# Pipelining the expert tile loop one tile deeper and overlapping the combine phase's chunks, with a split final chunk

A Trainium2 kernel in raw Bass, reviewed for correctness before it was run.

## The reference

~~~python
import numpy as np
import jax
import jax.numpy as jnp
def _softmax(x, axis=-1):
    return jax.nn.softmax(x, axis=axis)
def _gelu(x):
    return jax.nn.gelu(x, approximate=True)
def _silu(x):
    return jax.nn.silu(x)
def _sigmoid(x):
    return jax.nn.sigmoid(x)
def _layernorm(x, axis=-1, eps=1e-05):
    m = jnp.mean(x, axis=axis, keepdims=True)
    v = jnp.var(x, axis=axis, keepdims=True)
    return (x - m) / jnp.sqrt(v + eps)
def _scatter_add(tgt, idx, src, axis=0):
    return tgt.at[idx].add(src)
def _segment_sum(src, seg, n):
    return jax.ops.segment_sum(src, seg, n)
kernel_name = 'mk_adj_ffn_d1_adj_r2_215cf8'
def setup_inputs(seed: int=0):
    np.random.seed(seed)
    _w = jnp.asarray
    def _rec_inputs():
        import jax
        import jax.numpy as jnp
        _gk = jax.random.key(seed)
        x = -0.0002928 + 1 * jax.random.normal(jax.random.fold_in(_gk, 1), (64, 128, 128), jnp.float32)
        _a = jax.random.bernoulli(jax.random.fold_in(_gk, 2), 0.0625, (64, 128, 128))
        _a = jnp.logical_or(_a, jnp.swapaxes(_a, -1, -2))
        _a = jnp.logical_or(_a, jnp.eye(128, dtype=bool))
        adj = _a.astype(jnp.int32)
        return (x, adj)
    x, adj = _rec_inputs()
    def _L0_gnn_setup():
        import jax, jax.numpy as jnp
        import numpy as np
        NEG_INF = -1000000000.0
        LEAKY_SLOPE = 0.2
        key = jax.random.key(seed)
        k1, k2, k3, k4 = jax.random.split(key, 4)
        B, N, D_in, D_out = (8, 1024, 128, 128)
        x = jax.random.normal(k1, (B, N, D_in), dtype=jnp.float32)
        adj_matrix = jax.random.randint(k2, (B, N, N), 0, 2, dtype=jnp.int32)
        W = jax.random.normal(k3, (D_out, D_in), dtype=jnp.float32) / np.sqrt(D_in)
        a = jax.random.normal(k4, (1, 2 * D_out), dtype=jnp.float32) / np.sqrt(2 * D_out)
        return {'x': x, 'adj_matrix': adj_matrix, 'W': W, 'a': a}
    _L0_gnn_all = _L0_gnn_setup()
    _L0_gnn_in = {k: v for k, v in _L0_gnn_all.items() if k in ('W', 'a')}
    del _L0_gnn_all
    def _L0_ffn_setup():
        import jax, jax.numpy as jnp
        import numpy as np
        B, S, H, F, E, K = (8, 2048, 128, 256, 16, 2)
        EPS = 1e-05
        key = jax.random.key(seed)
        ks = jax.random.split(key, 9)
        sc = 0.02
        return {'x': jax.random.normal(ks[0], (B, S, H), dtype=jnp.float32), 'gate_w': jax.random.normal(ks[1], (H, E), dtype=jnp.float32) * sc, 'gate_b': jnp.zeros((E,), dtype=jnp.float32), 'w1': jax.random.normal(ks[2], (E, H, F), dtype=jnp.float32) * sc, 'b1': jnp.zeros((E, F), dtype=jnp.float32), 'w2': jax.random.normal(ks[3], (E, F, H), dtype=jnp.float32) * sc, 'b2': jnp.zeros((E, H), dtype=jnp.float32), 'gamma': jnp.ones((H,), dtype=jnp.float32), 'beta': jnp.zeros((H,), dtype=jnp.float32)}
    _L0_ffn_all = _L0_ffn_setup()
    _L0_ffn_in = {k: v for k, v in _L0_ffn_all.items() if k in ('gate_w', 'gate_b', 'w1', 'b1', 'w2', 'b2', 'gamma', 'beta')}
    del _L0_ffn_all
    return {'x': x, 'adj': adj, 'L0_gnn_W': _L0_gnn_in['W'], 'L0_gnn_a': _L0_gnn_in['a'], 'L0_ffn_gate_w': _L0_ffn_in['gate_w'], 'L0_ffn_gate_b': _L0_ffn_in['gate_b'], 'L0_ffn_w1': _L0_ffn_in['w1'], 'L0_ffn_b1': _L0_ffn_in['b1'], 'L0_ffn_w2': _L0_ffn_in['w2'], 'L0_ffn_b2': _L0_ffn_in['b2'], 'L0_ffn_gamma': _L0_ffn_in['gamma'], 'L0_ffn_beta': _L0_ffn_in['beta']}
def reference(x, adj, L0_gnn_W, L0_gnn_a, L0_ffn_gate_w, L0_ffn_gate_b, L0_ffn_w1, L0_ffn_b1, L0_ffn_w2, L0_ffn_b2, L0_ffn_gamma, L0_ffn_beta):
    import jax
    import jax.numpy as jnp
    def _L0_gnn_ref(x, adj_matrix, W, a):
        import jax, jax.numpy as jnp
        import numpy as np
        NEG_INF = -1000000000.0
        LEAKY_SLOPE = 0.2
        h = jnp.einsum('bnd,od->bno', x, W)
        D = h.shape[-1]
        a_left, a_right = (a[0, :D], a[0, D:])
        e = (h @ a_left)[:, :, None] + (h @ a_right)[:, None, :]
        e = jnp.where(e > 0, e, LEAKY_SLOPE * e)
        e = jnp.where(adj_matrix == 0, NEG_INF, e)
        alpha = jax.nn.softmax(e, axis=-1)
        return jnp.einsum('bij,bjd->bid', alpha, h)
    def _L0_ffn_ref(x, gate_w, gate_b, w1, b1, w2, b2, gamma, beta):
        import jax, jax.numpy as jnp
        import numpy as np
        B, S, H, F, E, K = (8, 2048, 128, 256, 16, 2)
        EPS = 1e-05
        gate_logits = x @ gate_w + gate_b
        topk_vals, topk_idx = jax.lax.top_k(gate_logits, K)
        topk_w = jax.nn.softmax(topk_vals, axis=-1)
        h = jax.nn.relu(jnp.einsum('bsh,ehf->bsef', x, w1) + b1)
        expert_out = jnp.einsum('bsef,efh->bseh', h, w2) + b2
        sel = jnp.take_along_axis(expert_out, topk_idx[:, :, :, None], axis=2)
        moe = jnp.sum(topk_w[..., None] * sel, axis=2)
        y = x + moe
        mu = jnp.mean(y, axis=-1, keepdims=True)
        var = jnp.var(y, axis=-1, keepdims=True)
        return (y - mu) / jnp.sqrt(var + EPS) * gamma + beta
    x = x + _L0_gnn_ref(_layernorm(x, axis=-1), adj, L0_gnn_W, L0_gnn_a)
    x = x + _L0_ffn_ref(_layernorm(x, axis=-1), L0_ffn_gate_w, L0_ffn_gate_b, L0_ffn_w1, L0_ffn_b1, L0_ffn_w2, L0_ffn_b2, L0_ffn_gamma, L0_ffn_beta)
    return x
_drawn_inputs = setup_inputs
def setup_inputs(seed=0):
    import zlib
    import numpy as np
    out = dict(_drawn_inputs(seed))
    spreads = {'L0_ffn_gate_b': (0.0, 0.1),
     'L0_ffn_b1': (0.0, 0.8),
     'L0_ffn_b2': (0.0, 0.1),
     'L0_ffn_gamma': (1.0, 0.2),
     'L0_ffn_beta': (0.0, 0.1)}
    factors = {'L0_ffn_w1': 3.696, 'L0_ffn_w2': 2.906}
    for name, (base, spread) in spreads.items():
        noise = np.random.default_rng([zlib.crc32(name.encode()), seed]).standard_normal(out[name].shape)
        drawn = base * np.exp(spread * noise) if base else spread * noise
        out[name] = jnp.asarray(drawn.astype(out[name].dtype))
    for name, factor in factors.items():
        out[name] = (out[name] * factor).astype(out[name].dtype)
    return out
~~~

## The kernel before

This version passed the check below.

Parts that the change does not touch are left out, as marked.

~~~python
from contextlib import ExitStack
import concourse.bass as bass
from concourse import mybir
F32 = mybir.dt.float32
BF16 = mybir.dt.bfloat16
I32 = mybir.dt.int32
U32 = mybir.dt.uint32
ALU = mybir.AluOpType
ACT = mybir.ActivationFunctionType
X = mybir.AxisListType.X
P = 128
G, N, D = 64, 128, 128
E, F, K = 16, 256, 2
FH = F // P
CH = 8
NC = G // CH
ROUNDS = NC // 2
GR = 4
TOK = G * N
T = 2 * P
RW = D + 4
REGION = TOK + T
TILES = 80
SPARE = TILES - TOK * K // T
RING = 4
TROUNDS = TILES // RING
NOWHERE = 1 << 20
SLOPE = 0.2
EPS = 1e-5
FAR = -1e30
WB = F + FH
# ... lines 32 to 49 left out
def build(nc, x, adj, W, a, gate_w, gate_b, w1, b1, w2, b2, gamma, beta, out):
    xs_buf = nc.dram_tensor("expert_rows", (E * REGION + SPARE * T, RW), F32, kind="Internal").ap()
    y_buf = nc.dram_tensor("results", (TOK * K, D), F32, kind="Internal").ap()
    u_buf = nc.dram_tensor("u_rows", (NC, P, CH * D), F32, kind="Internal").ap()
# ... lines 54 to 58 left out
    with ExitStack() as ctx:
        def sb(name, shape, dt=F32):
            return ctx.enter_context(nc.sbuf_tensor(name, shape, dt))
        def sem(name):
            return ctx.enter_context(nc.semaphore(name))
        def sems(names):
            return [sem(n) for n in names.split()]
        bank = [ctx.enter_context(nc.psum_tensor(f"bank{i}", [P, 512], F32)) for i in range(8)]
# ... lines 67 to 78 left out
        FILL = 2
# ... lines 80 to 82 left out
        WT = sb("WT", [P, D])
# ... lines 84 to 138 left out
        rows = [sb(f"rows{i}", [P, 2, RW]) for i in range(RING)]
        place = [sb(f"place{i}", [P, 2], U32) for i in range(RING)]
        y_sb = [sb(f"y_sb{i}", [P, 2, D]) for i in range(RING)]
        rowsT = [sb(f"rowsT{i}", [P, T]) for i in range(2)]
        w1t = [sb(f"w1t{i}", [P, WB]) for i in range(2)]
        hid = [[sb(f"hid{i}_{j}", [P, T]) for j in range(FH)] for i in range(2)]
        yt = [mem[:].rearrange("p (k w) -> p k w", k=CH) for mem in (xs_mem, adj_mem)]
        wt = [sb(f"wt{i}", [P, K * CH]) for i in range(2)]
        (small_in, loaded, ones_set, ident_set, consts, vec_done, pool_done, prep_done, prep_copied,
         pool_turns) = sems(
            "small_in loaded ones_set ident_set consts vec_done pool_done prep_done prep_copied "
            "pool_turns")
        x_in = sems("x_in0 x_in1")
        adj_in = sems("adj_in0 adj_in1")
        (moments1, guess1, scale1, xT_done, xT_ready, h_done, h_ready, mask_ready, z_done,
         y_ready, max_ready, exp_ready, pT_done, pT_ready, pv_done, x1_done, moments2, guess2,
         u_ready, u2_ready, uT_done, uT_ready, gate_done, both_ready, rank_done, gap_ready,
         odds_ready, pos_ready, seen_ready) = sems(
            "moments1 guess1 scale1 xT_done xT_ready h_done h_ready mask_ready z_done "
            "y_ready max_ready exp_ready pT_done pT_ready pv_done x1_done moments2 guess2 "
            "u_ready u2_ready uT_done uT_ready gate_done both_ready rank_done gap_ready "
            "odds_ready pos_ready seen_ready")
        xn_ready = sems("xn_ready0 xn_ready1")
        ln_done = sems("ln_done0 ln_done1")
        x1_kept = sems("x1_kept0 x1_kept1")
        u_out = sems("u_out0 u_out1")
        sent = sems("sent0 sent1")
        emptied = sems("emptied0 emptied1")
        (count_done, tiles_ready, cum_done, tab_ready, tab_done, tables_ready,
         tails_ready) = sems(
            "count_done tiles_ready cum_done tab_ready tab_done tables_ready tails_ready")
        rows_in = [sem(f"rows_in{i}") for i in range(RING)]
        y_sent = [sem(f"y_sent{i}") for i in range(RING)]
        (rowsT_done, rowsT_ready, place_ready, w1_ready, hid_done, hid_ready, y_done,
         y_added) = sems("rowsT_done rowsT_ready place_ready w1_ready hid_done hid_ready y_done y_added")
        c_weights, c_second, c_moments, c_guess, c_scale, c_normed, c_scaled, out_ready, beta_added = sems(
            "c_weights c_second c_moments c_guess c_scale c_normed c_scaled out_ready beta_added")
        c_in = sems("c_in0 c_in1")
        out_done = sems("out_done0 out_done1")
        SMALL, LOADS, POOL_CONSTS, FILLS = 4, 7, 13, SPARE * 2 // FILL
        block = ctx.enter_context(nc.Block())
        def empty_tails(eng, half):
            with eng.Fori(half * (E // 2), (half + 1) * (E // 2)) as e:
                start = eng.value_load(tail_i[0:1, bass.ds(e, 1)], min_val=0, max_val=E * REGION - T)
                eng.dma_start(xs_buf[bass.ds(start, T), :].rearrange("(p k) w -> p k w", k=2), empty[:]).then_inc(emptied[half], 16)
        @block.sync
        def _(sp):
            def load_chunk(c, par):
                sp.dma_start(xs[par][:], x_v[c]).then_inc(x_in[par], 16)
                sp.dma_start(adj_sb[par][:], adj_v[c]).then_inc(adj_in[par], 16)
            with nc.allow_non_contiguous_dma(reason="vectors with one element to a partition"):
                sp.dma_start(xs[0][:], x_v[0]).then_inc(x_in[0], 16)
# ... lines 191 to 197 left out
                sp.dma_start(w1_v[:, :, 0:F], w1.rearrange("e h f -> h e f")).then_inc(loaded, 16)
                for j in range(FH):
                    sp.dma_start(w1_v[:, :, F + j], b1[:, j * P:(j + 1) * P].rearrange("e p -> p e")).then_inc(loaded, 16)
                sp.dma_start(w2_sb[:].rearrange("p (e j d) -> p e j d", e=E, j=FH),
                             w2.rearrange("e (j p) d -> p e j d", p=P)).then_inc(loaded, 16)
                sp.dma_start(b2_sb[:].rearrange("p e d -> p (e d)"),
                             b2.rearrange("(o e) d -> o (e d)", o=1).to_broadcast([P, E * D])).then_inc(loaded, 16)
                sp.dma_start(gamma_sb[:], gamma.rearrange("(o d) -> o d", o=1).to_broadcast([P, D])).then_inc(loaded, 16)
                sp.dma_start(beta_sb[:], beta.rearrange("(o d) -> o d", o=1).to_broadcast([P, D])).then_inc(loaded, 16)
            sp.wait_ge(pool_done, POOL_CONSTS)
# ... lines 208 to 210 left out
            def store_u(c, par):
                sp.wait_ge(u_ready, 2 * c + 2)
                sp.dma_start(u_v[c], u[par][0][:, :, 0:D]).then_inc(u_out[par], 16)
            def attention_io(r, first, last):
                for par in range(2):
                    c = 2 * r + par
                    if not first or par == 1:
                        store_u(c - 1, 1 - par)
                    sp.wait_ge(x1_done, 2 * c + 2)
                    sp.dma_start(x1_all[:, bass.ds(c * CH, CH), :], x1[par][:]).then_inc(x1_kept[par], 16)
                    if not last:
                        load_chunk(c + 2, par)
            rounds(sp, ROUNDS, attention_io)
            store_u(NC - 1, 1)
            sp.wait_ge(tails_ready, 1)
            empty_tails(sp, 0)
            sp.wait_ge(tables_ready, 1)
            for half in range(2):
                sp.wait_ge(emptied[half], 16 * (E // 2 + (FILLS if half == 0 else 0)))
            for par in range(2):
                sp.wait_ge(sent[par], ROUNDS * CH * K * 16)
            def load_rows(i, q):
                row = sp.value_load(tab_i[1:2, bass.ds(i, 1)], min_val=0, max_val=E * REGION + (SPARE - 1) * T)
                sp.dma_start(rows[q][:], xs_buf[bass.ds(row, T), :].rearrange("(p k) w -> p k w", k=2)).then_inc(rows_in[q], 16)
            for q in range(RING):
                load_rows(q, q)
            with sp.Fori(0, TROUNDS - 1) as r:
                for q in range(RING):
                    i = RING * r + q
                    sp.wait_ge(rowsT_done, i + 1)
                    sp.wait_ge(place_ready, i + 1)
                    load_rows(i + RING, q)
            def load_results(c, par):
                sp.dma_start(yt[par][:], y_v[c]).then_inc(c_in[par], 16)
                sp.dma_start(u[par][0][:, :, 0:D], u_v[c]).then_inc(c_in[par], 16)
            def store(c, par):
                sp.wait_ge(out_ready, c + 1)
                sp.dma_start(out_v[c], xn[par][:]).then_inc(out_done[par], 16)
            for q in range(RING):
                sp.wait_ge(y_sent[q], 32 * TROUNDS)
            for par in range(2):
                sp.wait_ge(u_out[par], 16 * ROUNDS)
                load_results(par, par)
            def combine_io(r, first, last):
                for par in range(2):
                    c = 2 * r + par
                    if not last:
                        sp.wait_ge(c_moments, c + 1)
                        load_results(c + 2, par)
                    if not first or par == 1:
                        store(c - 1, 1 - par)
            rounds(sp, ROUNDS, combine_io)
            store(NC - 1, 1)
            for par in range(2):
                sp.wait_ge(out_done[par], 16 * ROUNDS)
        @block.vector
        def _(dve):
            v = nc.vector
            S = Steps(dve, vec_done)
            def bc(ap, shape):
                return ap.to_broadcast(shape)
            def mean_and_var(w):
                m = nrm[w]
                me, qe, mo, qo = (stat[w][:, :, i] for i in (1, 2, 4, 5))
                s = [S.did(v.tensor_tensor(m[:, 2, :], me, mo, ALU.subtract)),
                     S.did(v.tensor_tensor(m[:, 3, :], qe, qo, ALU.add)),
                     S.did(v.tensor_tensor(m[:, 1, :], me, mo, ALU.add))]
                S.wait(s[0])
                S.did(v.scalar_tensor_tensor(out=m[:, 4, :], in0=m[:, 2, :], scalar=0.25, in1=m[:, 2, :],
                                             op0=ALU.mult, op1=ALU.mult))
                S.wait(s[1])
                S.did(v.tensor_scalar(m[:, 5, :], m[:, 3, :], 1.0 / D, EPS, ALU.mult, ALU.add))
                S.wait(s[2])
                s = S.did(v.tensor_scalar(m[:, 0, :], m[:, 1, :], 0.5, None, ALU.mult))
                S.wait(s - 1)
                return v.tensor_tensor(m[:, 6, :], m[:, 4, :], m[:, 5, :], ALU.add)
            def rstd(w):
                m = nrm[w]
                S.wait(S.did(v.tensor_tensor(m[:, 1, :], m[:, 7, :], m[:, 7, :], ALU.mult)))
                S.wait(S.did(v.tensor_tensor(m[:, 2, :], m[:, 1, :], m[:, 6, :], ALU.mult)))
                S.wait(S.did(v.tensor_scalar(m[:, 3, :], m[:, 2, :], -0.5, 1.5, ALU.mult, ALU.add)))
                S.wait(S.did(v.tensor_tensor(m[:, 9, :], m[:, 3, :], m[:, 7, :], ALU.mult)))
            def offset(w):
                return v.scalar_tensor_tensor(out=nrm[w][:, 10, :], in0=nrm[w][:, 0, :], scalar=-1.0,
                                              in1=nrm[w][:, 9, :], op0=ALU.mult, op1=ALU.mult)
            def make_mask(c, par, r):
                dve.wait_ge(adj_in[par], 16 * (r + 1))
                for g in range(2):
                    v.tensor_scalar(mask[g][:], adj_sb[par][:, g * GR:(g + 1) * GR, :].rearrange("p k n -> p (k n)"),
                                    0.0, FAR, ALU.is_equal, ALU.mult).then_inc(mask_ready, 1)
            def norm_first_group(par):
                for k in range(GR):
# ... lines 303 to 317 left out
            dve.wait_ge(prep_done, 2)
            v.tensor_copy(v_rep[:], bc(ps_h[:, 0:2].unsqueeze(2), [P, 2, P])).then_inc(prep_copied, 1)
            dve.wait_ge(guess1, 1)
            rstd(0)
# ... lines 322 to 326 left out
            def pick(src, at, dst, fill):
# ... lines 328 to 339 left out
                S.wait(s)
                S.wait(S.did(v.tensor_tensor(dst, cand[:], bc(top[:, at + 1, :].unsqueeze(2), [P, CH, E]), ALU.is_equal)))
            def gate(c, par, fill):
                dve.wait_ge(gate_done, c + 1)
# ... lines 344 to 348 left out
                pick(l2, 2, oh[:, 1], fill)
                v.tensor_tensor(both_b[:], oh[:, 0], oh[:, 1], ALU.add).then_inc(both_ready, 1)
                v.tensor_tensor(top[:, 4, :], top[:, 2, :], top[:, 0, :], ALU.subtract).then_inc(gap_ready, 1)
                dve.wait_ge(both_ready, c + 1)
                s = S.did(v.tensor_reduce(seen_new[:], both_b[:].rearrange("p k e -> p e k"), X, ALU.add))
                dve.wait_ge(odds_ready, c + 1)
                S.wait(S.did(v.tensor_scalar(top[:, 6, :], top[:, 5, :], 1.0, None, ALU.add)))
                s = S.did(v.reciprocal(top[:, 7, :], top[:, 6, :]))
                dve.wait_ge(rank_done, c + 1)
# ... lines 358 to 367 left out
                with nc.allow_low_precision(reason="one whole number and zeros, added in float32"):
                    v.tensor_reduce(pos[par][:], picked[:].rearrange("p j k e -> p (j k) e"), X, ALU.add).then_inc(pos_ready, 1)
                S.wait(s2)
                v.tensor_copy(seen_b[:], seen[:]).then_inc(seen_ready, 1)
            def norm_u(c, par, r):
                wait(dve, sent[par], CH * K * 16 * r)
                wait(dve, u_out[par], 16 * r)
                for j in range(K):
                    d = u[par][j][:, :, D].bitcast(I32)
# ... lines 377 to 425 left out
            start = [0, 0]
            def attention(r, first, last):
                if not first and not last:
                    S.base, S.n = start[0] + (r - 1) * PER_ROUND, 0
# ... lines 430 to 437 left out
            PER_ROUND = 126
# ... lines 439 to 442 left out
            dve.wait_ge(count_done, 1)
            v.tensor_tensor(tail_i[:], ps_gate[:, 0:E], region[:], ALU.add).then_inc(tails_ready, 1)
            S.wait(S.did(v.tensor_scalar(tiles_i[:], ps_h[0:E, 0:P], 1.0 / T, (T - 1) / (2.0 * T), ALU.mult, ALU.add)))
            v.tensor_copy(tiles_b[:], tiles_i[:]).then_inc(tiles_ready, 1)
            dve.wait_ge(cum_done, 1)
            S.wait(S.did(v.tensor_copy(cums[:], ps_h[:, 0:3 * E])))
            S.did(v.tensor_scalar(skip[:], cums[:, 2 * E:], -1.0, float(REGION // T), ALU.mult, ALU.add))
            S.wait(S.did(v.tensor_tensor(tab_cmp[:], bc(iota_t[:], [P, E]), cums[:, 0:E], ALU.is_ge)))
            S.did(v.tensor_tensor(tab_mul[:], tab_cmp[:], skip[:], ALU.mult))
            s = S.did(v.tensor_reduce(tab[:, 2:3], tab_cmp[:], X, ALU.add))
            S.wait(s - 1)
            S.did(v.tensor_reduce(tab[:, 3:4], tab_mul[:], X, ALU.add))
            S.wait(s)
            S.did(v.tensor_scalar(tab[:, 0:1], tab[:, 2:3], float(E - 1), None, ALU.min))
            S.wait(s + 1)
            S.wait(S.did(v.tensor_tensor(tab[:, 4:5], tab[:, 3:4], iota_t[:], ALU.add)))
            v.tensor_scalar(tab[:, 1:2], tab[:, 4:5], float(T), None, ALU.mult).then_inc(tab_ready, 1)
            dve.wait_ge(tab_done, 1)
            v.tensor_copy(tab_i[:], ps_h[0:2, 0:P]).then_inc(tables_ready, 1)
            dve.wait_ge(tables_ready, 1)
            def expert_of(i):
                return dve.value_load(tab_i[0:1, bass.ds(i, 1)], min_val=0, max_val=E - 1)
            def tile_weights(i, q):
                e = expert_of(i)
                wait(dve, hid_ready, FH * (i - 1))
                v.tensor_scalar(w1t[q % 2][:], w1_sb[:, bass.ds(e * WB, WB)], 1.0, None, ALU.mult).then_inc(w1_ready, 1)
            def tiles(r, first, last):
                for q in range(RING):
                    i = RING * r + q
                    if not (last and q == RING - 1):
                        tile_weights(i + 1, q + 1)
                    e = expert_of(i)
                    wait(dve, y_sent[q], 32 * r)
                    dve.wait_ge(rows_in[q], 16 * (r + 1))
                    v.tensor_copy(place[q][:], rows[q][:, :, D].bitcast(U32)).then_inc(place_ready, 1)
                    dve.wait_ge(y_done, i + 1)
                    v.tensor_tensor(y_sb[q][:], ps_y[q % 2][:, 0:T].rearrange("p (k d) -> p k d", k=2),
                                    bc(b2_sb[:, bass.ds(e, 1), :], [P, 2, D]), ALU.add).then_inc(y_added, 1)
            tile_weights(0, 0)
            for par in range(2):
                dve.wait_ge(x1_kept[par], 16 * ROUNDS)
            v.tensor_tensor(x1_all[:], x1_all[:], bc(beta_sb[:].unsqueeze(1), [P, NC * CH, D]), ALU.add).then_inc(beta_added, 1)
            rounds(dve, TROUNDS, tiles)
            S.base, S.n = S.base + S.n, 0
            def combine(r, first, last):
                if not first and not last:
                    S.base, S.n = start[0] + (r - 1) * C_ROUND, 0
                if last:
                    S.base, S.n = start[0] + (ROUNDS - 2) * C_ROUND, 0
                for par in range(2):
                    c = 2 * r + par
                    v.tensor_copy(wt[par][:], wt_all[:, bass.ds(c * (K * CH), K * CH)]).then_inc(c_weights, 1)
                    dve.wait_ge(c_weights, c + 1)
                    dve.wait_ge(c_in[par], 32 * (r + 1))
                    acc = u[par][1][:, :, 0:D]
                    for k in range(CH):
                        s = S.did(v.scalar_tensor_tensor(out=acc[:, k, :], in0=yt[par][:, k, 0:D],
                                                         scalar=wt[par][:, k:k + 1], in1=u[par][0][:, k, 0:D],
                                                         op0=ALU.mult, op1=ALU.add))
                    dve.wait_ge(c_second, c + 1)
                    for g in range(2):
                        S.wait(s - GR * (1 - g))
                        half = slice(g * GR, (g + 1) * GR)
                        S.did(v.tensor_tensor(acc[:, half, :], acc[:, half, :], yt[par][:, half, D:2 * D], ALU.add))
                    for k in range(CH):
                        S.wait(s + 1 + k // GR)
                        S.did(v.bn_stats(stat[1][:, k, :], acc[:, k, :]))
                    S.wait(S.n)
                    mean_and_var(1).then_inc(c_moments, 1)
                    dve.wait_ge(c_guess, c + 1)
                    rstd(1)
                    offset(1).then_inc(c_scale, 1)
                if first:
                    start[0] = S.base + S.n
                elif not last:
                    assert S.n == C_ROUND, S.n
            C_ROUND = 2 * (CH + 2 + CH + 6 + 4)
            rounds(dve, ROUNDS, combine)
        @block.scalar
        def _(act):
            s = nc.scalar
            def guess_of(w, n, done):
                s.activation(nrm[w][:, 8, :], nrm[w][:, 6, :], ACT.Ln).then_inc(ln_done[w], 1)
                act.wait_ge(ln_done[w], n)
                s.activation(nrm[w][:, 7, :], nrm[w][:, 8, :], ACT.Exp, scale=-0.5).then_inc(done, 1)
            def norm_rows(dst, src, w, ks):
                for k in ks:
                    ins = s.activation(dst[:, k, :], src[:, k, 0:D], ACT.Identity, bias=nrm[w][:, 10, k:k + 1],
                                       scale=nrm[w][:, 9, k:k + 1])
                return ins
            def norm_second_group(c, par):
                act.wait_ge(scale1, c + 1)
                norm_rows(xn[par], xs[par], 0, range(GR, CH)).then_inc(xn_ready[1], 1)
            def guess_first(c):
                act.wait_ge(moments1, c + 1)
                guess_of(0, c + 1, guess1)
            def turned(c):
                for g in range(2):
                    act.wait_ge(xT_done, 2 * c + g + 1)
                    s.activation(xT[g][:], ps_xT[:], ACT.Copy).then_inc(xT_ready, 1)
            def scored(c):
                for g in range(2):
                    act.wait_ge(z_done, 2 * c + g + 1)
                    s.activation(z02[g][:], ps_z[g][:], ACT.Copy, scale=SLOPE).then_inc(y_ready, 1)
            def projected(c, par):
                for g in range(2):
                    act.wait_ge(h_done, 2 * c + g + 1)
                    s.activation(h_sb[par][g][:], ps_h[:], ACT.Copy).then_inc(h_ready, 1)
            def u_turned(c, g):
                act.wait_ge(uT_done, 2 * c + g + 1)
                s.activation(uT[g][:], ps_uT[:], ACT.Copy).then_inc(uT_ready, 1)
            def u_copied(c, par):
                act.wait_ge(u_ready, 2 * c + 2)
                s.activation(u[par][1][:, :, 0:D], u[par][0][:, :, 0:D], ACT.Copy).then_inc(u2_ready, 1)
            def odds(c):
                act.wait_ge(gap_ready, c + 1)
                s.activation(top[:, 5, :], top[:, 4, :], ACT.Exp).then_inc(odds_ready, 1)
            def chunk(c, par, prev, ahead):
                for g in range(2):
                    act.wait_ge(max_ready, 2 * c + g + 1)
                    for k in range(GR):
                        ins = s.activation(prob[g][:, k, :], score[g][:, k, :], ACT.Exp, bias=negmax[g][:, k:k + 1],
                                           accum_out=sums[g][:, k:k + 1])
                    ins.then_inc(exp_ready, 1)
                for g in range(2):
                    act.wait_ge(pT_done, 2 * c + g + 1)
                    s.activation(pT[g][:], ps_pT[:], ACT.Copy).then_inc(pT_ready, 1)
                    if prev:
# ... lines 571 to 581 left out
                if ahead:
                    projected(c + 1, 1 - par)
                act.wait_ge(moments2, c + 1)
                guess_of(1, c + 1, guess2)
            s.preload_act_table_set("natural_log_exp_and_others")
# ... lines 587 to 589 left out
            scored(0)
            projected(0, 0)
            def attention(r, first, last):
                for par in range(2):
                    chunk(2 * r + par, par, not first or par == 1, not last or par == 0)
            rounds(act, ROUNDS, attention)
            for g in range(2):
                u_turned(NC - 1, g)
            u_copied(NC - 1, 1)
            odds(NC - 1)
            act.wait_ge(tails_ready, 1)
            empty_tails(act, 1)
            def evacuate(i, q):
                act.wait_ge(rowsT_done, i + 1)
                s.activation(rowsT[q % 2][:], ps_rT[q % 2][:, 0:T], ACT.Copy).then_inc(rowsT_ready, 1)
            def tiles(r, first, last):
                for q in range(RING):
                    i = RING * r + q
                    for j in range(FH):
                        act.wait_ge(hid_done, FH * i + j + 1)
                        s.activation(hid[q % 2][j][:], ps_hid[j][:, 0:T], ACT.Relu,
                                     bias=w1t[q % 2][:, F + j:F + j + 1]).then_inc(hid_ready, 1)
                    if not (last and q == RING - 1):
                        evacuate(i + 1, q + 1)
            evacuate(0, 0)
            rounds(act, TROUNDS, tiles)
            def weigh_second(c, par, r):
                act.wait_ge(c_in[par], 32 * (r + 1))
                act.wait_ge(c_weights, c + 1)
                for k in range(CH):
                    second = yt[par][:, k, D:2 * D]
                    ins = s.activation(second, second, ACT.Copy, scale=wt[par][:, CH + k:CH + k + 1])
                ins.then_inc(c_second, 1)
            def combine(r, first, last):
                for par in range(2):
                    c = 2 * r + par
                    act.wait_ge(c_moments, c + 1)
                    guess_of(1, NC + c + 1, c_guess)
                    if not last or par == 0:
                        weigh_second(c + 1, 1 - par, r + par)
                    wait(act, out_done[par], 16 * r)
                    act.wait_ge(c_scale, c + 1)
                    norm_rows(xn[par], u[par][1], 1, range(CH)).then_inc(c_normed, 1)
            weigh_second(0, 0, 0)
            rounds(act, ROUNDS, combine)
        @block.tensor
        def _(pe):
            t = nc.tensor
            def mm(out_, lhsT, rhs, start=True, stop=True):
                return t.matmul(out_, lhsT, rhs, start=start, stop=stop)
            pe.wait_ge(ident_set, 1)
            pe.wait_ge(small_in, 16 * SMALL)
            t.transpose(ps_h[:, 0:D], W_sb[:], ident[:]).then_inc(prep_done, 1)
            pe.wait_ge(prep_copied, 1)
            mm(ps_h[:, 0:2], W_sb[:], a_sb[:]).then_inc(prep_done, 1)
            pe.wait_ge(prep_copied, 2)
            pe.wait_ge(consts, 1)
            pe.wait_ge(pool_done, POOL_CONSTS)
            def turn_x(c, par, g):
# ... lines 649 to 652 left out
                for k in range(GR):
                    ins = t.transpose(ps_xT[:, k * N:(k + 1) * N], xn[par][:, g * GR + k, :], ident[:])
                ins.then_inc(xT_done, 1)
            def scores(c, g):
                n = 2 * c + g
                pe.wait_ge(xT_ready, n + 1)
                pe.wait_ge(mask_ready, n + 1)
                mm(ps_z[g][:], v_rep[:, 1, :], xT[g][:], True, False)
                for k in range(GR):
                    mm(ps_z[g][:, k * N:(k + 1) * N], xT[g][:, k * N:(k + 1) * N], v_rep[:, 0, :], False, False)
                mm(ps_z[g][:], ident_b[:], mask[g][:], False, True).then_inc(z_done, 1)
            def project(c, g):
                wait(pe, h_ready, 2 * c + g)
# ... lines 666 to 699 left out
            def ranks(c):
# ... lines 701 to 707 left out
                mm(ps_gate[:, w:2 * w], ones_b[:], seen_b[:].unsqueeze(1).to_broadcast([P, CH, E]),
                   False, True).then_inc(rank_done, 1)
            def attention(r, first, last):
                for par in range(2):
                    c = 2 * r + par
# ... lines 713 to 736 left out
            for g in range(2):
                project(0, g)
            rounds(pe, ROUNDS, attention)
            for g in range(2):
                turn_u(NC - 1, 1, g, 2 * NC)
            logits(NC - 1)
            ranks(NC - 1)
            pe.wait_ge(seen_ready, NC)
            mm(ps_gate[:, 0:E], ones_b[:], seen_b[:])
            mm(ps_h[0:E, 0:P], seen_b[:], ones_b[:]).then_inc(count_done, 1)
            pe.wait_ge(tiles_ready, 1)
            mm(ps_h[:, 0:3 * E], tiles_b[:], cum48[:]).then_inc(cum_done, 1)
            pe.wait_ge(tab_ready, 1)
            t.transpose(ps_h[0:2, 0:P], tab[:, 0:2], ident[:]).then_inc(tab_done, 1)
            pe.wait_ge(tables_ready, 1)
            def turn_rows(i, q, r):
                pe.wait_ge(rows_in[q % RING], 16 * (r + 1))
                wait(pe, rowsT_ready, i - 1)
                for k in range(2):
                    ins = t.transpose(ps_rT[q % 2][:, k * P:(k + 1) * P], rows[q % RING][:, k, 0:D], ident[:])
                ins.then_inc(rowsT_done, 1)
            def tiles(r, first, last):
                for q in range(RING):
                    i = RING * r + q
                    pe.wait_ge(rowsT_ready, i + 1)
                    pe.wait_ge(w1_ready, i + 1)
                    wait(pe, hid_ready, FH * i)
                    for j in range(FH):
                        mm(ps_hid[j][:, 0:T], w1t[q % 2][:, j * P:(j + 1) * P], rowsT[q % 2][:]).then_inc(hid_done, 1)
                    if not (last and q == RING - 1):
                        turn_rows(i + 1, q + 1, r + (q + 1) // RING)
                    e = pe.value_load(tab_i[0:1, bass.ds(i, 1)], min_val=0, max_val=E - 1)
                    wait(pe, y_added, i - 1)
                    for j in range(FH):
                        pe.wait_ge(hid_ready, FH * i + j + 1)
                        for k in range(2):
                            ins = mm(ps_y[q % 2][:, k * D:(k + 1) * D], hid[q % 2][j][:, k * P:(k + 1) * P],
                                     w2_sb[:, bass.ds(e * (FH * D) + j * D, D)], j + k == 0, j + k == FH)
                    ins.then_inc(y_done, 1)
            turn_rows(0, 0, 0)
            rounds(pe, TROUNDS, tiles)
        @block.gpsimd
        def _(pool):
            p = nc.gpsimd
            S = Steps(pool, pool_done)
            S.wait(S.did(p.memset(ident[:], 1.0)))
            p.affine_select(ident[:], ident[:], pattern=[[-1, P]], compare_op=ALU.is_equal, fill=0.0, base=0,
                            channel_multiplier=1).then_inc(ident_set, 1)
            S.did(p.memset(cum48[:], 1.0))
            for par in range(2):
                for j in range(K):
                    p.memset(u[par][j][:, :, D:RW], 0.0)
            p.memset(empty[:], 0.0)
            S.wait(S.did(p.memset(before_b[:], 1.0)))
            S.did(p.affine_select(before_b[:], before_b[:], pattern=[[1, P]], compare_op=ALU.is_gt, fill=0.0, base=0,
                                  channel_multiplier=-1))
# ... lines 793 to 802 left out
            S.did(ins)
            S.did(p.iota(empty[:, :, D].bitcast(I32), pattern=[[0, FILL]], base=NOWHERE, channel_multiplier=0))
            S.did(p.memset(empty[:, :, D + 1:], 0.0))
            def send(r, first, last):
                for par in range(2):
                    pool.wait_ge(pos_ready, 2 * r + par + 1)
                    pool.wait_ge(u2_ready, 2 * r + par + 1)
                    pool.sem_inc(pool_turns, 1)
                    for j in range(K):
                        for k in range(CH):
                            p.indirect_dma_start(xs_buf, bass.IndirectOffsetOnAxis(ap=pos[par][:, j * CH + k:j * CH + k + 1], axis=0),
                                                 u[par][j][:, k, :], None).then_inc(sent[par], 16)
            rounds(pool, ROUNDS, send)
            def send_results(r, first, last):
                for q in range(RING):
                    pool.wait_ge(y_added, RING * r + q + 1)
                    pool.sem_inc(pool_turns, 1)
                    for k in range(2):
                        p.indirect_dma_start(y_buf, bass.IndirectOffsetOnAxis(ap=place[q][:, k:k + 1], axis=0),
                                             y_sb[q][:, k, :], None, bounds_check=TOK * K - 1,
                                             oob_is_err=False).then_inc(y_sent[q], 16)
            rounds(pool, TROUNDS, send_results)
            pool.wait_ge(beta_added, 1)
            def combine(r, first, last):
                for par in range(2):
                    c = 2 * r + par
                    pool.wait_ge(c_normed, c + 1)
                    p.tensor_tensor(xn[par][:], xn[par][:], gamma_sb[:].unsqueeze(1).to_broadcast([P, CH, D]),
                                    ALU.mult).then_inc(c_scaled, 1)
                    pool.wait_ge(c_scaled, c + 1)
                    pool.sem_inc(pool_turns, 1)
                    p.tensor_tensor(xn[par][:], xn[par][:], x1_all[:, bass.ds(c * CH, CH), :], ALU.add).then_inc(out_ready, 1)
            rounds(pool, ROUNDS, combine)
_INS = ["x", "adj", "L0_gnn_W", "L0_gnn_a", "L0_ffn_gate_w", "L0_ffn_gate_b", "L0_ffn_w1", "L0_ffn_b1", "L0_ffn_w2",
        "L0_ffn_b2", "L0_ffn_gamma", "L0_ffn_beta"]
def kernel(**inputs):
    import numpy as _np
    import concourse.bacc as _bacc
    from concourse import mybir as _mybir
    from concourse.bass_utils import run_bass_kernel_spmd as _run
    nc = _bacc.Bacc("TRN2", target_bir_lowering=False, num_devices=1)
    arrays, args = {}, []
    for name in _INS:
        arr = _np.ascontiguousarray(inputs[name])
        arrays[f"in_{name}"] = arr
        args.append(nc.dram_tensor(f"in_{name}", arr.shape, _mybir.dt.from_np(arr.dtype), kind="ExternalInput").ap())
    out = nc.dram_tensor("out_0", (G, N, D), _mybir.dt.float32, kind="ExternalOutput").ap()
# ... lines 850 to 853 left out
~~~

## The change

The expert loop is skewed so that TensorE computes the first layer of tile i+1 and turns the rows of tile i+2 before the second layer of tile i, with ScalarE running one tile ahead. GpSimd sends results two tiles per wake-up. In the combine phase the stored u rows are fetched before the expert results are all in, and VectorE does the first weighted add of the next chunk while ScalarE computes the current chunk's rstd guess. The last chunk is normalised, scaled and stored in two halves, with VectorE doing GpSimd's share to shorten the tail.

~~~diff
--- before.py
+++ after.py
@@ -170,10 +170,10 @@
         rows_in = [sem(f"rows_in{i}") for i in range(RING)]
         y_sent = [sem(f"y_sent{i}") for i in range(RING)]
         (rowsT_done, rowsT_ready, place_ready, w1_ready, hid_done, hid_ready, y_done,
          y_added) = sems("rowsT_done rowsT_ready place_ready w1_ready hid_done hid_ready y_done y_added")
-        c_weights, c_second, c_moments, c_guess, c_scale, c_normed, c_scaled, out_ready, beta_added = sems(
-            "c_weights c_second c_moments c_guess c_scale c_normed c_scaled out_ready beta_added")
+        c_first, last_ready, c_weights, c_second, c_moments, c_guess, c_scale, c_normed, c_scaled, out_ready, beta_added = sems(
+            "c_first last_ready c_weights c_second c_moments c_guess c_scale c_normed c_scaled out_ready beta_added")
         c_in = sems("c_in0 c_in1")
         out_done = sems("out_done0 out_done1")
         SMALL, LOADS, POOL_CONSTS, FILLS = 4, 7, 13, SPARE * 2 // FILL
         block = ctx.enter_context(nc.Block())
@@ -241,29 +241,36 @@
                     sp.wait_ge(place_ready, i + 1)
                     load_rows(i + RING, q)
             def load_results(c, par):
                 sp.dma_start(yt[par][:], y_v[c]).then_inc(c_in[par], 16)
+            def load_u(c, par):
                 sp.dma_start(u[par][0][:, :, 0:D], u_v[c]).then_inc(c_in[par], 16)
             def store(c, par):
                 sp.wait_ge(out_ready, c + 1)
                 sp.dma_start(out_v[c], xn[par][:]).then_inc(out_done[par], 16)
+            for par in range(2):
+                sp.wait_ge(u_out[par], 16 * ROUNDS)
+                load_u(par, par)
             for q in range(RING):
                 sp.wait_ge(y_sent[q], 32 * TROUNDS)
             for par in range(2):
-                sp.wait_ge(u_out[par], 16 * ROUNDS)
                 load_results(par, par)
             def combine_io(r, first, last):
                 for par in range(2):
                     c = 2 * r + par
                     if not last:
                         sp.wait_ge(c_moments, c + 1)
                         load_results(c + 2, par)
+                        load_u(c + 2, par)
                     if not first or par == 1:
                         store(c - 1, 1 - par)
             rounds(sp, ROUNDS, combine_io)
-            store(NC - 1, 1)
+            for g in range(2):
+                sp.wait_ge(last_ready, g + 1)
+                half = slice(g * GR, (g + 1) * GR)
+                sp.dma_start(out_v[NC - 1][:, half, :], xn[1][:, half]).then_inc(out_done[1], 16)
             for par in range(2):
-                sp.wait_ge(out_done[par], 16 * ROUNDS)
+                sp.wait_ge(out_done[par], 16 * (ROUNDS + par))
         @block.vector
         def _(dve):
             v = nc.vector
             S = Steps(dve, vec_done)
@@ -483,42 +490,53 @@
                 dve.wait_ge(x1_kept[par], 16 * ROUNDS)
             v.tensor_tensor(x1_all[:], x1_all[:], bc(beta_sb[:].unsqueeze(1), [P, NC * CH, D]), ALU.add).then_inc(beta_added, 1)
             rounds(dve, TROUNDS, tiles)
             S.base, S.n = S.base + S.n, 0
+            def add_first(c, par, r):
+                v.tensor_copy(wt[par][:], wt_all[:, bass.ds(c * (K * CH), K * CH)]).then_inc(c_weights, 1)
+                dve.wait_ge(c_weights, c + 1)
+                dve.wait_ge(c_in[par], 32 * (r + 1))
+                for k in range(CH):
+                    ins = v.scalar_tensor_tensor(out=u[par][1][:, k, 0:D], in0=yt[par][:, k, 0:D], scalar=wt[par][:, k:k + 1],
+                                                 in1=u[par][0][:, k, 0:D], op0=ALU.mult, op1=ALU.add)
+                    if k % GR == GR - 1:
+                        ins.then_inc(c_first, 1)
             def combine(r, first, last):
                 if not first and not last:
                     S.base, S.n = start[0] + (r - 1) * C_ROUND, 0
                 if last:
                     S.base, S.n = start[0] + (ROUNDS - 2) * C_ROUND, 0
                 for par in range(2):
                     c = 2 * r + par
-                    v.tensor_copy(wt[par][:], wt_all[:, bass.ds(c * (K * CH), K * CH)]).then_inc(c_weights, 1)
-                    dve.wait_ge(c_weights, c + 1)
-                    dve.wait_ge(c_in[par], 32 * (r + 1))
                     acc = u[par][1][:, :, 0:D]
-                    for k in range(CH):
-                        s = S.did(v.scalar_tensor_tensor(out=acc[:, k, :], in0=yt[par][:, k, 0:D],
-                                                         scalar=wt[par][:, k:k + 1], in1=u[par][0][:, k, 0:D],
-                                                         op0=ALU.mult, op1=ALU.add))
                     dve.wait_ge(c_second, c + 1)
                     for g in range(2):
-                        S.wait(s - GR * (1 - g))
+                        dve.wait_ge(c_first, 2 * c + g + 1)
                         half = slice(g * GR, (g + 1) * GR)
-                        S.did(v.tensor_tensor(acc[:, half, :], acc[:, half, :], yt[par][:, half, D:2 * D], ALU.add))
+                        s = S.did(v.tensor_tensor(acc[:, half, :], acc[:, half, :], yt[par][:, half, D:2 * D], ALU.add))
                     for k in range(CH):
-                        S.wait(s + 1 + k // GR)
+                        S.wait(s - 1 + k // GR)
                         S.did(v.bn_stats(stat[1][:, k, :], acc[:, k, :]))
                     S.wait(S.n)
                     mean_and_var(1).then_inc(c_moments, 1)
+                    if not last or par == 0:
+                        add_first(c + 1, 1 - par, r + par)
                     dve.wait_ge(c_guess, c + 1)
                     rstd(1)
                     offset(1).then_inc(c_scale, 1)
                 if first:
                     start[0] = S.base + S.n
                 elif not last:
                     assert S.n == C_ROUND, S.n
-            C_ROUND = 2 * (CH + 2 + CH + 6 + 4)
+            C_ROUND = 2 * (2 + CH + 6 + 4)
+            add_first(0, 0, 0)
             rounds(dve, ROUNDS, combine)
+            for g in range(2):
+                half = slice(g * GR, (g + 1) * GR)
+                dve.wait_ge(c_normed, NC - 1 + g + 1)
+                S.wait(S.did(v.tensor_tensor(xn[1][:, half], xn[1][:, half], bc(gamma_sb[:].unsqueeze(1), [P, GR, D]), ALU.mult)))
+                v.tensor_tensor(xn[1][:, half], xn[1][:, half],
+                                x1_all[:, (NC - 1) * CH + g * GR:(NC - 1) * CH + (g + 1) * GR], ALU.add).then_inc(last_ready, 1)
         @block.scalar
         def _(act):
             s = nc.scalar
             def guess_of(w, n, done):
@@ -601,18 +619,23 @@
             empty_tails(act, 1)
             def evacuate(i, q):
                 act.wait_ge(rowsT_done, i + 1)
                 s.activation(rowsT[q % 2][:], ps_rT[q % 2][:, 0:T], ACT.Copy).then_inc(rowsT_ready, 1)
+            def hidden(i, q):
+                if not (isinstance(i, int) and i < 2):
+                    act.wait_ge(y_done, i - 1)
+                for j in range(FH):
+                    act.wait_ge(hid_done, FH * i + j + 1)
+                    s.activation(hid[q % 2][j][:], ps_hid[j][:, 0:T], ACT.Relu,
+                                 bias=w1t[q % 2][:, F + j:F + j + 1]).then_inc(hid_ready, 1)
             def tiles(r, first, last):
                 for q in range(RING):
                     i = RING * r + q
-                    for j in range(FH):
-                        act.wait_ge(hid_done, FH * i + j + 1)
-                        s.activation(hid[q % 2][j][:], ps_hid[j][:, 0:T], ACT.Relu,
-                                     bias=w1t[q % 2][:, F + j:F + j + 1]).then_inc(hid_ready, 1)
                     if not (last and q == RING - 1):
                         evacuate(i + 1, q + 1)
+                        hidden(i + 1, q + 1)
             evacuate(0, 0)
+            hidden(0, 0)
             rounds(act, TROUNDS, tiles)
             def weigh_second(c, par, r):
                 act.wait_ge(c_in[par], 32 * (r + 1))
                 act.wait_ge(c_weights, c + 1)
@@ -628,9 +651,13 @@
                     if not last or par == 0:
                         weigh_second(c + 1, 1 - par, r + par)
                     wait(act, out_done[par], 16 * r)
                     act.wait_ge(c_scale, c + 1)
-                    norm_rows(xn[par], u[par][1], 1, range(CH)).then_inc(c_normed, 1)
+                    if last and par == 1:
+                        norm_rows(xn[par], u[par][1], 1, range(GR)).then_inc(c_normed, 1)
+                        norm_rows(xn[par], u[par][1], 1, range(GR, CH)).then_inc(c_normed, 1)
+                    else:
+                        norm_rows(xn[par], u[par][1], 1, range(CH)).then_inc(c_normed, 1)
             weigh_second(0, 0, 0)
             rounds(act, ROUNDS, combine)
         @block.tensor
         def _(pe):
@@ -754,18 +781,21 @@
                 wait(pe, rowsT_ready, i - 1)
                 for k in range(2):
                     ins = t.transpose(ps_rT[q % 2][:, k * P:(k + 1) * P], rows[q % RING][:, k, 0:D], ident[:])
                 ins.then_inc(rowsT_done, 1)
+            def hidden(i, q):
+                pe.wait_ge(rowsT_ready, i + 1)
+                pe.wait_ge(w1_ready, i + 1)
+                wait(pe, hid_ready, FH * i)
+                for j in range(FH):
+                    mm(ps_hid[j][:, 0:T], w1t[q % 2][:, j * P:(j + 1) * P], rowsT[q % 2][:]).then_inc(hid_done, 1)
             def tiles(r, first, last):
                 for q in range(RING):
                     i = RING * r + q
-                    pe.wait_ge(rowsT_ready, i + 1)
-                    pe.wait_ge(w1_ready, i + 1)
-                    wait(pe, hid_ready, FH * i)
-                    for j in range(FH):
-                        mm(ps_hid[j][:, 0:T], w1t[q % 2][:, j * P:(j + 1) * P], rowsT[q % 2][:]).then_inc(hid_done, 1)
                     if not (last and q == RING - 1):
-                        turn_rows(i + 1, q + 1, r + (q + 1) // RING)
+                        hidden(i + 1, q + 1)
+                    if not (last and q >= RING - 2):
+                        turn_rows(i + 2, q + 2, r + (q + 2) // RING)
                     e = pe.value_load(tab_i[0:1, bass.ds(i, 1)], min_val=0, max_val=E - 1)
                     wait(pe, y_added, i - 1)
                     for j in range(FH):
                         pe.wait_ge(hid_ready, FH * i + j + 1)
@@ -773,8 +803,10 @@
                             ins = mm(ps_y[q % 2][:, k * D:(k + 1) * D], hid[q % 2][j][:, k * P:(k + 1) * P],
                                      w2_sb[:, bass.ds(e * (FH * D) + j * D, D)], j + k == 0, j + k == FH)
                     ins.then_inc(y_done, 1)
             turn_rows(0, 0, 0)
+            hidden(0, 0)
+            turn_rows(1, 1, 0)
             rounds(pe, TROUNDS, tiles)
         @block.gpsimd
         def _(pool):
             p = nc.gpsimd
@@ -814,10 +846,11 @@
                                                  u[par][j][:, k, :], None).then_inc(sent[par], 16)
             rounds(pool, ROUNDS, send)
             def send_results(r, first, last):
                 for q in range(RING):
-                    pool.wait_ge(y_added, RING * r + q + 1)
-                    pool.sem_inc(pool_turns, 1)
+                    if q % 2 == 0:
+                        pool.wait_ge(y_added, RING * r + q + 2)
+                        pool.sem_inc(pool_turns, 1)
                     for k in range(2):
                         p.indirect_dma_start(y_buf, bass.IndirectOffsetOnAxis(ap=place[q][:, k:k + 1], axis=0),
                                              y_sb[q][:, k, :], None, bounds_check=TOK * K - 1,
                                              oob_is_err=False).then_inc(y_sent[q], 16)
@@ -825,8 +858,10 @@
             pool.wait_ge(beta_added, 1)
             def combine(r, first, last):
                 for par in range(2):
                     c = 2 * r + par
+                    if last and par == 1:
+                        break
                     pool.wait_ge(c_normed, c + 1)
                     p.tensor_tensor(xn[par][:], xn[par][:], gamma_sb[:].unsqueeze(1).to_broadcast([P, CH, D]),
                                     ALU.mult).then_inc(c_scaled, 1)
                     pool.wait_ge(c_scaled, c + 1)
~~~

## The check

The check is the build for the chip, then a run in the instruction-level simulator with its race detector on. The run must end, and the outputs must be finite and agree with the reference within bounds. The ways it can end:

A. it passes
B. a data race: two accesses to the same memory (SBUF, PSUM or DRAM) that nothing orders, a PSUM bank conflict among them
C. a semaphore race: a wait that different increments can meet, or an increment or clear that is not ordered with a wait and can change what the wait sees
D. deadlock or hang: instructions wait on each other for ever, whether the build finds the cycle, the simulator stops, or the run times out
E. NaN or inf turns up in an output or on the way
F. wrong values: finite, but they differ from the reference by more than the check allows
G. a read of memory that was never written or still holds another tile's data, or an access out of bounds
H. the build refuses the kernel: no space, an operand or instruction that the hardware rules do not allow, or a check of the builder such as low-precision accumulation
I. the chip stops the program with an error

## The review, before the run

**Expert loop, found safe**
- `rowsT`: `evacuate(i+1)` overwrites what `hidden(i-1)` read. ScalarE has by then waited for `hid_done` of tile i.
- `ps_rT`: `turn_rows(i+2)` waits `rowsT_ready >= i+1`, so tile i has left that buffer. `hidden(i+1)` just before it waited for i+2.
- `hid`: `act.wait_ge(y_done, i - 1)` means y(0..i-2) are done, and y(i-2) is the last reader of `hid[i % 2]`.
- `ps_hid` is guarded by `hid_ready >= FH * i`. `w1t` is guarded by `wait(dve, hid_ready, FH * (i - 1))`. `ps_y` is unchanged.
- Ends: the last round skips `hidden` at q=3 and `turn_rows` at q=2,3, so no tile 80 is touched. `r + (q + 2) // RING` gives the right `rows_in` count.
- Deadlock: `hidden(2)` on ScalarE needs y(0), which of ScalarE's tile work needs only `hidden(0)` and `evacuate(1)`, both issued before `hidden(2)`. GpSimd waits for `y_added` 4r+2 and 4r+4, while VectorE needs a slot back only four tiles later. No cycle.

**Combine counts, found safe**
- VectorE steps per chunk are 2 + 8 + 6 + 4 = 20, which matches `C_ROUND`. `s - 1 + k // GR` names the right add.
- `c_in` receives 32 per chunk, from `load_u` plus `load_results`. The early `load_u` follows the `sent` and `u_out` waits.
- `c_normed` ends at 9 and VectorE waits for 8 and 9. `out_ready` ends at 7 and `store(6)` needs 7. `out_done[1]` gets 3 + 2 = 5 stores, equal to `ROUNDS + par`.
- `wt[par]`: the old weights' ScalarE reader is covered by the `c_second` wait.
- `nrm[1]` rows 9 and 10 are rewritten only after `c_guess`, which follows the previous `norm_rows` in ScalarE order.

**Least trust: `u[par][1]`, the accumulator**

`add_first(c + 1, 1 - par, r + par)` writes `u[1-par][1]`. The last reader of that buffer is ScalarE's `norm_rows(xn[par], u[par][1], 1, ...)` for chunk c-1.

Formerly the first add of chunk c+1 followed `dve.wait_ge(c_guess, c + 1)`. ScalarE computes that guess after `norm_rows` of chunk c-1, so the wait ordered the two. The call now stands before that wait.

With numbers, `add_first(2)` runs inside chunk 1 and overwrites `u[0][1]`. Besides `c_in[1] >= 32` (the loads of chunk 1, which SP issues before its combine loop), the waits that VectorE has passed in the combine phase by then are these:
- `c_guess >= 1`: ScalarE's guess for chunk 0, issued before `norm_rows(0)`.
- `c_second >= 2`: `weigh_second(1)`, which stands before `act.wait_ge(c_scale, c + 1)` and `norm_rows(0)` in the same ScalarE pass.
- `c_in[0] >= 64`: the loads of chunk 2, which SP issues after `c_moments >= 1` with no store before them.
- `c_weights`, `c_first` and the step counter: VectorE's own.

None of these follows `norm_rows(0)`. VectorE never waits for `c_normed` until the tail. ScalarE may therefore still be reading `u[0][1][:, k, 0:D]` when VectorE writes chunk 2's sums there. The same hole recurs for every chunk from 2 to 7.

Timing probably hides it. After `c_scale`, VectorE does two 512-wide adds, eight `bn_stats` and the moment chain, while ScalarE does eight 128-wide activations. The values would then come out right. Being likely earlier is still not an order: the Trainium skill's architecture overview says engines run in parallel and synchronise only through semaphores. A detector that follows semaphore order should report it.

A wait for `c_normed >= c` before the first add of chunk c+1, when c is at least 1, would close it. This wait makes no cycle, since `norm_rows(c-1)` needs only `c_scale` of c-1 and an older store.

**Numerics**: the sums keep their order. The last chunk's gamma and beta steps only move to another engine.

Chances: A 13%, B 78%, C 3%, D 2%, E 0.5%, F 2%, G 0.5%, H 0.5%, I 0.5%.
Forecast: B.

## The result

The version failed with a data race.

~~~text
RaceCondition: Single-core race (core 0)
WRITE(u0_1) without proper synchronization with prior op READ(u0_1) which is Activation instruction #491, but this WRITE is only synchronized with Activation instructions through #490.
Prior Instruction I-3022 : ACT Activation wait:S[c_scale]>=1 out=[dt.float32@xn0_set:[[1024, 128], [1, 128]]] in=[dt.float32@u0_1_set:[[1056, 128], [1, 128]], dt.float32@nrm1_set+80:[[96, 128], [1, 1]], dt.float32@nrm1_set+72:[[96, 128], [1, 1]], 0] func=ActivationFunctionType.Identity 
Current Instruction I-2194 : DVE TensorScalarPtr wait:S[c_in0]>=64 out=[dt.float32@u0_1_set:[[1056, 128], [1, 128]]] in=[dt.float32@xs_set:[[2048, 128], [1, 128]], dt.float32@wt0_set:[[16, 128], [1, 1]], dt.float32@u0_0_set:[[1056, 128], [1, 128]]] op0=AluOpType.mult reverse0=False op1=AluOpType.add reverse1=False apply_transpose=False is_tensor_scalar_addr=False is_scalar_tensor_tensor=True is_tensor_tensor_scan=False negate_second_output=False 
~~~

## The repair

A later version passed the same check. Against the failing version:

~~~diff
--- before.py
+++ after.py
@@ -470,37 +470,39 @@
             def expert_of(i):
                 return dve.value_load(tab_i[0:1, bass.ds(i, 1)], min_val=0, max_val=E - 1)
             def tile_weights(i, q):
                 e = expert_of(i)
                 wait(dve, hid_ready, FH * (i - 1))
                 v.tensor_scalar(w1t[q % 2][:], w1_sb[:, bass.ds(e * WB, WB)], 1.0, None, ALU.mult).then_inc(w1_ready, 1)
             def tiles(r, first, last):
                 for q in range(RING):
                     i = RING * r + q
-                    if not (last and q == RING - 1):
-                        tile_weights(i + 1, q + 1)
+                    if not (last and q >= RING - 2):
+                        tile_weights(i + 2, q + 2)
                     e = expert_of(i)
                     wait(dve, y_sent[q], 32 * r)
                     dve.wait_ge(rows_in[q], 16 * (r + 1))
                     v.tensor_copy(place[q][:], rows[q][:, :, D].bitcast(U32)).then_inc(place_ready, 1)
                     dve.wait_ge(y_done, i + 1)
                     v.tensor_tensor(y_sb[q][:], ps_y[q % 2][:, 0:T].rearrange("p (k d) -> p k d", k=2),
                                     bc(b2_sb[:, bass.ds(e, 1), :], [P, 2, D]), ALU.add).then_inc(y_added, 1)
             tile_weights(0, 0)
+            tile_weights(1, 1)
             for par in range(2):
                 dve.wait_ge(x1_kept[par], 16 * ROUNDS)
             v.tensor_tensor(x1_all[:], x1_all[:], bc(beta_sb[:].unsqueeze(1), [P, NC * CH, D]), ALU.add).then_inc(beta_added, 1)
             rounds(dve, TROUNDS, tiles)
             S.base, S.n = S.base + S.n, 0
             def add_first(c, par, r):
                 v.tensor_copy(wt[par][:], wt_all[:, bass.ds(c * (K * CH), K * CH)]).then_inc(c_weights, 1)
                 dve.wait_ge(c_weights, c + 1)
                 dve.wait_ge(c_in[par], 32 * (r + 1))
+                wait(dve, c_normed, c - 1)
                 for k in range(CH):
                     ins = v.scalar_tensor_tensor(out=u[par][1][:, k, 0:D], in0=yt[par][:, k, 0:D], scalar=wt[par][:, k:k + 1],
                                                  in1=u[par][0][:, k, 0:D], op0=ALU.mult, op1=ALU.add)
                     if k % GR == GR - 1:
                         ins.then_inc(c_first, 1)
             def combine(r, first, last):
                 if not first and not last:
                     S.base, S.n = start[0] + (r - 1) * C_ROUND, 0
                 if last:
~~~

## Which parts matter

Each of these was run through the same check:

- only the part of the repair at lines 479 to 480 (from `if not (last and q == RING - 1):`) of the failing version: read memory that it had not written, or went out of bounds ("RuntimeError: Attempt to read data for sbuf tensor w1t1 (id: 104) accessed memory that's uninitialized")
- only the part of the repair at lines 489 to 489 (from `for par in range(2):`) of the failing version: failed with a data race ("RaceCondition: Single-core race (core 0) / WRITE(w1t1) without proper synchronization with prior op WRITE(w1t1) which is DVE instruction #773, but this WRITE is only synchronized with DVE instructions through #771. / Prior Instruction I-1626 : DVE TensorScalarPtr out=[dt.float32@w1t1_set:[[258, 128], [1, 258]]] in=[dt.float32@w1_sb_set:R[DVE_tmp_1631][[4128, 128], [1, 258]], 1] op0=AluOpType.mult reverse0=False op1=AluOpType.bypass reverse1=False apply_transpose=False is_tensor_scalar_addr=False is_scalar_tensor_tensor=False is_tensor_tensor_scan=False n")
- only the part of the repair at lines 498 to 498 (from `for k in range(CH):`) of the failing version: passed the check

## Why

**The fault.** The call `add_first(c + 1, 1 - par, r + par)` was placed before `dve.wait_ge(c_guess, c + 1)`. In the version before, the first weighted add of chunk c+1 came after that wait. ScalarE computes the guess of chunk c after `norm_rows` of chunk c-1, so the wait also ordered VectorE's next write of `u[par][1]` after ScalarE's last read of it. That ordering was never stated in a wait of its own, and moving the add lost it.

**How the message comes about.**
- The write carries `wait:S[c_in0]>=64`. In `add_first` the wait is `32 * (r + 1)`, so r is 1 with par 0. That is `add_first(2, 0, 1)`, called in the pass of chunk 1.
- The read carries `wait:S[c_scale]>=1`. ScalarE waits for `c + 1`, so this is chunk 0. Its scalars are `nrm1_set+80` and `nrm1_set+72`, which are rows 10 and 9 at column 0. It is the first activation of `norm_rows(xn[par], u[par][1], 1, range(CH))`.
- In ScalarE's pass for chunk 0, `weigh_second(1, 1, 0)` stands just before that `norm_rows`. Its last activation raises `c_second` to 2, and VectorE waits for 2 in chunk 1. That fits "only synchronized with Activation instructions through #490": VectorE knows of everything up to that activation, and #491 is the first read it does not know of.
- `c_in` does not help. SP issues the loads for chunk 2 after `c_moments >= 1`, and nothing in that path follows `norm_rows` of chunk 0.

**The line that repairs it.** The repair adds `wait(dve, c_normed, c - 1)` in `add_first`. ScalarE raises `c_normed` on the last activation of each chunk's `norm_rows` (for the last chunk, on the last activation of each half, which no `add_first` waits for). A count of c-1 therefore means that chunks 0 to c-2 have been read, and c-2 is the previous user of the same parity. For c = 2 the wait is for 1, which covers the reported read.

This is a true ordering and not a way round the checker. It closes no cycle: `norm_rows` of chunk c-2 needs `c_scale` of that chunk, which VectorE gives before it reaches `add_first(c)`, and from c = 4 on the store of chunk c-4, which does not wait for `add_first(c)` either. For c = 0 and 1 the count is -1 and 0. The helper `wait` is left out above, but other calls pass it counts at or below zero too. The run of this line alone passed the check, so it is sufficient.

**Lines that have nothing to do with it.** The change to `tile_weights(i + 2, q + 2)` and the added `tile_weights(1, 1)` prefetch expert weights one tile further ahead. They belong together, and neither half works alone:
- With only the loop change, nothing writes `w1t[1]` before tile 1 is multiplied. The `w1_ready` count can still be met by `tile_weights(2, 2)`, which writes `w1t[0]`. That run stopped on an uninitialised read of `w1t1`.
- With only the added call, tile 1's weights are written twice by VectorE, and no wait between the two writes follows the first (the `x1_kept` waits are for SP's stores). That run stopped on a race between the two writes of `w1t1`.

Both runs stopped at another fault, on `w1t1`, so they say nothing about the `u0_1` race. The two lines together without the `c_normed` wait were not run. By the code the race would remain, since neither touches the combine phase.

**Not settled.** The failing run stopped at its first race. That chunks 3 to 7 had the same hole follows from the code and was not run separately. No run shows whether the values would have come out wrong.

## On a chip

Possibly: nothing but timing would keep VectorE from overwriting rows that ScalarE is still normalising, and then chunk c-1 would get finite, wrong outputs with no error. The Trainium skill's architecture overview says engines run in parallel, synchronise only through semaphores, and that unsynchronised access to the same memory is a real hazard. How often it would strike on a chip is not shown by any run above.

## The review in hindsight

The review was right in letter and in place. The step that decided it was to ask who last read `u[1-par][1]` before `add_first` writes it, and then to list the waits VectorE had passed in the combine phase and find that "None of these follows `norm_rows(0)`." The tool named that very pair, and the wait that the review proposed is the repair's line with c counted one lower.

One flaw is real, though it changed nothing. "Timing probably hides it" compared VectorE's work after `c_scale` with eight activations. It left out `wait(act, out_done[par], 16 * r)`, which stands before `norm_rows` on ScalarE. From the second round on, that wait can hold the reads back until an older store has landed. The margin is therefore less certain than the review made it sound.

## What to carry to other kernels

When work is moved earlier past a wait, list everything that wait ordered, not only the value it is named for. Here `c_guess` also told VectorE that the previous chunk's rows had been read, through ScalarE's program order. For each buffer the moved code writes, find the last reader on another engine and a wait that follows that read. When a prefetch is deepened, change its prologue and its loop together: each half alone failed above.
